# A change to a kernel

A Trainium2 kernel in raw Bass. Each change is traced through the code before it is run; then its result is given, and at the end why.

## The inputs

From the reference program:

~~~python
kernel_name = 'mk_xattn_ffn_d2_seqx_r8_6f5bc6'
~~~

The reference program's inputs, by name, type and shape:

~~~text
x: float32 [4, 256, 256]
ctx_2048: float32 [4, 512, 256]
mask_BxS2_ik0: int32 [4, 512]
L0_xattn_Wq: float32 [256, 256]
L0_xattn_bq: float32 [256]
L0_xattn_Wk: float32 [256, 256]
L0_xattn_bk: float32 [256]
L0_xattn_Wv: float32 [256, 256]
L0_xattn_bv: float32 [256]
L0_xattn_Wo: float32 [256, 256]
L0_xattn_bo: float32 [256]
L0_xattn_ln_gamma: float32 [256]
L0_xattn_ln_beta: float32 [256]
L0_xattn_residual_scale: float32 []
L0_ffn_w_router: float32 [8, 256]
L0_ffn_wg: float32 [8, 640, 256]
L0_ffn_wu: float32 [8, 640, 256]
L0_ffn_wd: float32 [8, 256, 640]
L0_ffn_sg: float32 [2, 640, 256]
L0_ffn_su: float32 [2, 640, 256]
L0_ffn_sd: float32 [2, 256, 640]
L1_xattn_Wq: float32 [256, 256]
L1_xattn_bq: float32 [256]
L1_xattn_Wkv: float32 [256, 512]
L1_xattn_bkv: float32 [512]
L1_xattn_Wp: float32 [256, 256]
L1_xattn_bp: float32 [256]
L1_ffn_Wr: float32 [256, 8]
L1_ffn_Wg: float32 [8, 256, 176]
L1_ffn_Wu: float32 [8, 256, 176]
L1_ffn_Wd: float32 [8, 176, 256]
L1_ffn_Sg: float32 [256, 704]
L1_ffn_Su: float32 [256, 704]
L1_ffn_Sd: float32 [704, 256]
L1_ffn_Wsg: float32 [256, 1]
~~~

## The kernel

This version passes the check below. Parts that the changes do not touch are left out, as marked.

~~~python
import math
from contextlib import ExitStack
import concourse.bass as bass
from concourse import mybir
F32 = mybir.dt.float32
F32R = mybir.dt.float32r
BF16 = mybir.dt.bfloat16
F16 = mybir.dt.float16
I32 = mybir.dt.int32
ALU = mybir.AluOpType
ACT = mybir.ActivationFunctionType
AX = mybir.AxisListType
P = 128
BATCH, SEQ, KEYS, D = 4, 256, 512, 256
# ... lines 15 to 17 left out
KT = KEYS // P
# ... lines 19 to 35 left out
        self.ring, self.ahead, self.before, self.after = ring, ahead, before, after
        self.reach, self.last = ring // steps, NE + before + after - 1
# ... lines 38 to 84 left out
    last = None
# ... lines 86 to 112 left out
def norm_block(nc, sh, sem, tag, router, experts, dram):
    with ExitStack() as ctx:
        def sb(name, shape, dt=F32):
            return ctx.enter_context(nc.sbuf_tensor(f"{name}_{tag}", shape, dt))
# ... lines 117 to 255 left out
def attention0_block(nc, sh, dram, sem):
# ... lines 257 to 262 left out
    with ExitStack() as ctx:
        def sb(name, shape, dt=F32):
            return ctx.enter_context(nc.sbuf_tensor(name, shape, dt))
# ... lines 266 to 278 left out
        values = sb("values", [P, KT, H, ROW])
        exp_max_now = sb("exp_max_now", [P, KT])
        probs = [sb(f"probs{i}", [P, 4, W]) for i in range(KT)]
# ... lines 282 to 286 left out
        ctx_in, ctx_hi_done, ctx_split, clip_turn = sem("ctx_in"), sem("ctx_hi_done"), sem("ctx_split"), sem("clip_turn")
# ... lines 288 to 293 left out
        with nc.Block() as block:
            @block.sync
            def _(sp):
                sp.dma_start(sh.x[:, :, :], dram["x"]).then_inc(x_in, 16)
                sp.dma_start(weights_raw[:, 0:CUT], dram["weights"][:, 0:CUT]).then_inc(w0_in, 16)
                sp.dma_start(ctx_raw[:, :, :], dram["ctx"][0]).then_inc(ctx_in, 16)
# ... lines 300 to 321 left out
                def load_ctx(batch):
                    sp.wait_ge(ctx_split, batch)
                    sp.dma_start(ctx_raw[:, :, :], dram["ctx"][batch % BATCH]).then_inc(ctx_in, 16)
# ... lines 325 to 334 left out
                sp.wait_ge(ctx_in, 16 * (BATCH + 2))
            @block.gpsimd
            def _(pool):
# ... lines 338 to 366 left out
                with pool.Fori(0, BATCH) as b:
                    pool.wait_ge(clip_done, 4 * QUADS * b + 2)
                    pool.sem_inc(clip_turn, 1)
                    pool.tensor_copy(exp_max_now[:, :], sh.exp_max[:, bass.ds(b * KT, KT), 0]).then_inc(max_set, 1)
                    pool.wait_ge(max_set, b + 1)
                    for g in range(QUADS):
                        group = QUADS * b + g
                        for i in range(KT):
# ... lines 375 to 382 left out
            def _(pe):
# ... lines 384 to 390 left out
                def fill_values(pair):
                    for kt in range(2 * pair, 2 * pair + 2):
                        rows = slice(kt * P, (kt + 1) * P)
                        last = three_pass(
                            pe, proj[0][:, kt % 2 * D:(kt % 2 + 1) * D],
# ... lines 396 to 404 left out
                def weigh(group, quad, i):
                    pe.wait_ge(clip_done, 4 * group + i + 3)
                    for h in range(4):
                        last = pe.matmul(out[quad % 2][h * ROW:(h + 1) * ROW, 0:W],
                                         values[:, i, quad * 4 + h, :],
                                         probs[i][:, h, :], start=i == 0, stop=i == KT - 1, skip_group_check=True)
# ... lines 411 to 423 left out
                pe.wait_ge(ctx_split, 1)
# ... lines 425 to 435 left out
                with pe.Fori(0, BATCH) as b:
                    for g in range(QUADS):
                        group, n = QUADS * b + g, 2 * b + g // 2 + 2
                        batch = (b + 1) % BATCH
                        for i in range(3):
                            pe.wait_ge(exp_done, 4 * group + i + 2)
                            scores(g, i + 1)
                            if g % 2 == 1 and i == 0:
# ... lines 444 to 449 left out
                                if g == 1:
                                    pe.wait_ge(ctx_split, b + 2)
# ... lines 452 to 478 left out
            def _(act):
# ... lines 480 to 502 left out
                with act.Fori(0, BATCH) as b:
                    for g in range(QUADS):
                        group, par = QUADS * b + g, g % 2
                        for i in range(KT):
# ... lines 507 to 517 left out
            def _(dve):
# ... lines 519 to 541 left out
                def split(n):
                    dve.tensor_copy(ctx_hi[:, :, :], ctx_raw[:, :, :]).then_inc(ctx_hi_done, 1)
                    dve.wait_ge(ctx_hi_done, n + 1)
                    dve.tensor_tensor(ctx_lo[:, :, :], ctx_raw[:, :, :], ctx_hi[:, :, :].bitcast(F32),
                                      ALU.subtract).then_inc(ctx_split, 1)
# ... lines 547 to 555 left out
                dve.wait_ge(ctx_in, 16)
# ... lines 557 to 583 left out
                with dve.Fori(0, BATCH) as b:
                    for g in range(QUADS):
# ... lines 586 to 590 left out
                        if g == 0:
                            take_values(1, 2 * b + 2)
                            dve.wait_ge(ctx_in, 16 * b + 32)
# ... lines 594 to 599 left out
def project_block(nc, sh, sem, tag, name):
    with ExitStack() as ctx:
        def sb(n, shape, dt=F32):
            return ctx.enter_context(nc.sbuf_tensor(f"{n}_{tag}", shape, dt))
# ... lines 604 to 676 left out
class Experts:
    def __init__(self, nc, ctx, sem, ffn):
        w, S, tag = ffn.width, ffn.ring, ffn.name
        def sb(n, shape, dt=F32):
            return ctx.enter_context(nc.sbuf_tensor(f"{n}_{tag}", shape, dt))
# ... lines 682 to 711 left out
def experts_block(nc, sh, dram, sem, own, out=None, ctx_early=None):
# ... lines 713 to 725 left out
    with ExitStack() as ctx:
        def sb(n, shape, dt=F32):
            return ctx.enter_context(nc.sbuf_tensor(f"{n}_{tag}", shape, dt))
# ... lines 729 to 758 left out
        def nth(step, it=0):
# ... lines 760 to 1004 left out
                    hidden(u, u, max(u - 1, 0))
                    for step in range(L):
                        if u == UA - 2 * (L - step) + 1:
                            low(step, (KA + step) % S)
                    if u == UA - 2:
                        rows_low(0, 0)
                for half in range(2):
                    add(half, UA - 1 + half)
                dve.wait_ge(added, NT)
                dve.sem_inc(y_read, 2)
                with dve.Fori(0, TILES // G) as it:
                    for l in range(GK):
                        v, tile, s = it * GK + l, it * G + l // K, (KA + l + L) % S
                        dve.wait_ge(silu_done, v + UA + 1)
                        dve.tensor_tensor(third(hid, l), third(silu, l), pair[l % 3][0:w, TILE:2 * TILE],
                                          ALU.mult).then_inc(mul_done, 1)
                        rows_hidden_low(l - 1, v + UA - 1)
                        low(v + L, s)
                        if l % K == TURN:
                            rows_low(l // K + 1, tile + 1)
                rows_hidden_low(V - 1, UA + V - 1)
                dve.wait_ge(hid_ready, HA + V)
                for u in range(UB):
                    hidden(u, UA + V + u, DA + V + max(u - 1, 0))
                    step = V + u // 2 + L
                    if u % 2 == 0 and step < V + KB:
                        low(step, (KA + step) % S)
                    if UB - 5 <= u < UB - 1 and not out:
                        mix(u - UB + 5)
                if out:
                    mix(0)
                    mix(1)
                dve.wait_ge(mixed, 4 * TQ if out else 8 * TQ)
                add(0, DA + V + UB - 1)
                add(1, DA + V + UB)
                dve.wait_ge(added, 2 * NT)
                if out:
                    mix(2)
                    mix(3)
                    dve.wait_ge(mixed, 8 * TQ)
def keys_queries1_block(nc, sh, dram, sem):
    KH = KT * H
    TH = NT * H
    TB = H // 4
    STEPS = 11
    TURNS = BATCH * 2 * TB
    QTURNS = TH // 16
    with ExitStack() as ctx:
        def sb(n, shape, dt=F32):
            return ctx.enter_context(nc.sbuf_tensor(f"{n}_k1", shape, dt))
        ctx_hi, ctx_lo = sb("ctx_hi", [P, C, KEYS], F32R), sb("ctx_lo", [P, C, KEYS], F32R)
        ctx_raw = [sh.heads[:, b * NT // 2:(b + 1) * NT // 2, :].rearrange("p t d -> p (t d)").rearrange(
            "p (c n) -> p c n", c=C) for b in range(2)]
        room = sh.q_stack[:, :, :].rearrange("p a n -> p (a n)").bitcast(F32).rearrange("p (i n) -> p i n", i=4)
        keys, scaled, parts = (room[:, i, :].rearrange("p (h d) -> p h d", d=HD) for i in range(1, 4))
        stage, stage_int = sh.q_stage[:, 0:KH, :, :], sh.q_stage[:, KH:2 * KH, :, :]
        scale, inverse, rest = sb("scale", [P, KH]), sb("inverse", [P, KH]), sb("rest", [P, KH])
        values = sh.values
        ones, bias_parts = sb("ones", [2, P], F32R), sb("bias_parts", [2, 3 * D], F32R)
        bias = sh.rows[0:2, ROWS["bq1"]:ROWS["bq1"] + 3 * D]
        queries = sh.heads[:, :, :].rearrange("p t (h d) -> p (t h) d", h=H)
        q_inverse = sb("q_inverse", [P, TH])
        q_ints = sh.q_stack[:, :, :].rearrange("p a (h x d) -> p (a h) x d", h=2, x=4)
        stats, aggr = sb("stats", [P, NT, 6]), sb("aggr", [P, NT, 2])
        rstd, xn, minus_mean = sb("rstd", [P, NT]), sh.values[:, NK - NT:NK, :], sb("minus_mean", [P, NT])
        kv = ctx.enter_context(nc.psum_tensor("kv", [P, KT, 2 * D], F32))
        turn = [ctx.enter_context(nc.psum_tensor(f"turn{i}_k1", [P, 8 * P], BF16)) for i in range(2)]
        xt_banks = [ctx.enter_context(nc.psum_tensor(f"xt_bank{n}_k1", [P, 512], F32)) for n in range(2)]
        xt_banks += [tile[:, :].bitcast(F32) for tile in turn]
        kv_keys = kv[:, :, 0:D].rearrange("p k (h d) -> p k h d", d=HD)
        q_bank = kv[:, :, :].rearrange("p k (h d) -> p (k h) d", d=HD)
        ctx_in, ctx_hi_done, ctx_split = sh.ctx_in, sem("ctx_hi_k1"), sem("ctx_split_k1")
        kv_done, kv_read, dve_step = sem("kv_done"), sem("kv_read"), sem("dve_step_k1")
        ints_ready, ints_staged, stage_set = sem("ints_ready_k1"), sem("ints_staged_k1"), sem("stage_set")
        stage_done, turned, stacked = sem("stage_done_k1"), sem("turned_k1"), sem("stacked_k1")
        inverse_ready, parts_set, bias_set, mean_ready = (
            sem("inverse_ready"), sem("parts_set"), sem("bias_set"), sh.mean_ready)
        q_done, q_read, staged, v_most_ready, v_scale_step = (
            sem(n) for n in ("q_done", "q_read", "staged_q1", "v_most_ready", "v_scale_step"))
        with nc.Block() as block:
# ... lines 1085 to 1091 stand in the diff
                def thrice(tile):
                    return tile[:, :].unsqueeze(2).to_broadcast([P, KH, 3])
                def inverse_parts(batch):
                    pool.wait_ge(inverse_ready, batch + 1)
                    pool.wait_ge(turned, batch * 2 * TB + 1)
                    pool.tensor_copy(stage_int[:, :, 3, 0:3], thrice(inverse)).then_inc(parts_set, 1)
                    pool.wait_ge(parts_set, 4 * batch + 5)
                    pool.tensor_tensor(rest[:, :], inverse[:, :], stage_int[:, :, 3, 0], ALU.subtract).then_inc(parts_set, 1)
                    pool.wait_ge(parts_set, 4 * batch + 6)
                    pool.tensor_copy(stage_int[:, :, 3, 3:6], thrice(rest)).then_inc(parts_set, 1)
                    pool.wait_ge(parts_set, 4 * batch + 7)
                    pool.tensor_tensor(stage_int[:, :, 3, 6:9], thrice(rest), stage_int[:, :, 3, 3:6],
                                       ALU.subtract).then_inc(parts_set, 1)
                pool.sem_inc(parts_set, 4)
                pool.memset(stage[:, :, 3, :], 0.0).then_inc(stage_set, 1)
                pool.memset(stage_int[:, :, 3, :], 0.0).then_inc(stage_set, 1)
                pool.wait_ge(stage_set, 2)
                for batch in range(1, BATCH):
                    pool.wait_ge(ctx_in, 16 * batch + 16)
                    pool.wait_ge(kv_done, KT * batch + 1)
                    pool.tensor_scalar(ctx_hi[:, :, :], ctx_raw[batch % 2], 1.0, 0.0, ALU.mult,
                                       ALU.add).then_inc(ctx_hi_done, 1)
                    pool.wait_ge(ctx_hi_done, batch + C)
                    pool.tensor_tensor(ctx_lo[:, :, :], ctx_raw[batch % 2], ctx_hi[:, :, :].bitcast(F32),
                                       ALU.subtract).then_inc(ctx_split, 1)
                    if batch == 1:
                        pool.memset(sh.v_int[:, :, :, HD:], 0.0).then_inc(stage_set, 1)
                    inverse_parts(batch - 1)
                inverse_parts(BATCH - 1)
                pool.wait_ge(stage_done, BATCH)
                pool.wait_ge(ints_staged, BATCH + 1)
                pool.memset(q_ints[:, :, 3, :], 0.0).then_inc(stage_set, 1)
                pool.wait_ge(v_most_ready, 1)
                pool.partition_all_reduce(sh.v_scale[:, :], sh.v_inverse[:, :], P, bass.bass_isa.ReduceOp.max).then_inc(
                    v_scale_step, 1)
                pool.wait_ge(v_scale_step, 1)
                pool.tensor_scalar(sh.v_scale[:, :], sh.v_scale[:, :], 1.0 / 127.0, 1e-8, ALU.mult,
                                   ALU.max).then_inc(v_scale_step, 1)
                pool.wait_ge(turned, TURNS + 1)
                pool.memset(sh.q_stage[:, :, 3, :], 0.0).then_inc(stage_set, 1)
                pool.wait_ge(stage_set, 5)
                pool.wait_ge(v_scale_step, 2)
            @block.tensor
            def _(pe):
                pe.sem_inc(kv_done, 1)
                pe.sem_inc(turned, 1)
                def add_bias(out, lo, hi, start=True, stop=False):
                    return pe.matmul(out, ones[:, :], bias_parts[:, lo:hi], start=start, stop=stop, skip_group_check=True)
                def project(batch):
                    first = isinstance(batch, int)
                    pe.wait_ge(ctx_split, batch + 1)
                    pe.wait_ge(kv_read, 2 * batch + 2)
                    if not first:
                        for kt in range(KT):
                            add_bias(kv[:, kt, :], D, 3 * D)
                    for kt in range(KT):
# ... lines 1148 to 1159 stand in the diff
                        add_bias(kv[:, t // 2, (t % 2) * D:(t % 2 + 1) * D], 0, D, t % 2 == 0)
                    for t in range(NT):
                        cols, out = slice(t * P, (t + 1) * P), kv[:, t // 2, (t % 2) * D:(t % 2 + 1) * D]
                        last = three_pass(pe, out, lambda c: (sh.xt_hi[:, c, cols], sh.xt_lo[:, c, cols]),
                                          lambda c: weight(sh, "q1", c), start=False, stop=True, check=False)
                        if t % 4 == 3:
                            last.then_inc(q_done, 1)
                def turn_keys(b):
                    pe.wait_ge(sh.lo_ready, 4 * 2 * C)
                    pe.wait_ge(stage_done, b + 1)
                    pe.wait_ge(ints_staged, b + 2)
                    pe.wait_ge(parts_set, 4 * b + 8)
                    for n in range(2 * TB):
                        pe.wait_ge(stacked, b * 2 * TB + n + 1)
                        for j in range(2 * KT):
                            hp, kt = 2 * (n % TB) + j // KT, j % KT
                            at = kt * H + 2 * hp
                            last = pe.transpose(turn[n % 2][:, j * P:(j + 1) * P],
                                                (stage, stage_int)[n // TB][:, at:at + 2, :, :].rearrange("p h a d -> p (h a d)"),
                                                sh.ident_bf[:, :])
                        last.then_inc(turned, 1)
                project(0)
                transpose_split_pe(pe, sh, 3, xn, xt_banks)
                with pe.Fori(0, BATCH - 1) as b:
                    project(b + 1)
                    turn_keys(b)
                project_queries()
                turn_keys(BATCH - 1)
                pe.wait_ge(stage_set, 4)
                for n in range(QTURNS):
                    pe.wait_ge(staged, n // (QTURNS // 2) + 1)
                    pe.wait_ge(stacked, TURNS + n + 1)
                    for j in range(8):
                        pair = 8 * n + j
                        last = pe.transpose(turn[n % 2][:, j * P:(j + 1) * P],
                                            q_ints[:, 2 * pair:2 * pair + 2, :, :].rearrange("p h a d -> p (h a d)"),
                                            sh.ident_bf[:, :])
                    last.then_inc(turned, 1)
            @block.scalar
            def _(act):
                act.wait_ge(ctx_in, 16)
                for c in range(C):
                    act.activation(ctx_hi[:, c, :], ctx_raw[0][:, c, :], ACT.Copy).then_inc(ctx_hi_done, 1)
                act.activation(ones[:, :], sh.ident[0:2, :], ACT.Copy, bias=1.0, scale=0.0).then_inc(bias_set, 1)
                act.activation(bias_parts[:, :], bias, ACT.Copy).then_inc(bias_set, 1)
                norm_act(act, sh, 3, rstd)
                act.wait_ge(mean_ready, 3)
                for t in range(NT):
                    act.activation(xn[:, t, :], sh.x[:, t, :], ACT.Identity, scale=rstd[:, t:t + 1],
                                   bias=minus_mean[:, t:t + 1]).then_inc(sh.xn_ready, 1)
                    if t == 0:
                        act.wait_ge(bias_set, 3)
                        act.activation(bias_parts[0:1, :], bias[0:1, :], ACT.Copy).then_inc(bias_set, 1)
                transpose_split_act(act, sh, 3, xt_banks)
                act.sem_inc(stacked, 2)
                with act.Fori(0, BATCH) as b:
                    act.wait_ge(ints_ready, b + 1)
                    act.wait_ge(turned, b * 2 * TB + 1)
                    act.activation(stage_int[:, :, 0:3, :], scaled[:, :, :].unsqueeze(2).to_broadcast([P, KH, 3, HD]),
                                   ACT.Copy).then_inc(ints_staged, 1)
                    for n in range(2 * TB):
                        act.wait_ge(turned, b * 2 * TB + n + 2)
                        pair = 2 * (n % TB)
                        act.activation((sh.k_stack, sh.ki_stack)[n // TB][:, pair:pair + 2, bass.ds(b * KEYS, KEYS)],
                                       turn[n % 2][:, :].rearrange("p (h k) -> p h k", h=2),
                                       ACT.Copy).then_inc(stacked, 1)
                act.wait_ge(ctx_split, BATCH)
                for n in range(QTURNS):
                    act.wait_ge(turned, TURNS + n + 2)
                    act.activation(sh.q_stack[:, 8 * n:8 * n + 8, :], turn[n % 2][:, :].rearrange("p (h k) -> p h k", h=8),
                                   ACT.Copy).then_inc(stacked, 1)
                act.wait_ge(stacked, 2 + TURNS + QTURNS)
            @block.vector
            def _(dve):
                def over(tile):
                    return tile[:, :].unsqueeze(2).to_broadcast([P, KH, HD])
                def by_tile(tile):
                    return tile.rearrange("p (k h) d -> p k h d", k=KT)
                step = Chain(dve, sh)
                dve.sem_inc(ints_staged, 1)
# ... lines 1240 to 1243 left out
                last.then_inc(ctx_split, 1)
# ... lines 1245 to 1247 left out
                dve.wait_ge(bias_set, 2)
                dve.tensor_tensor(bias_parts[:, :], bias, bias_parts[:, :].bitcast(F32), ALU.subtract).then_inc(bias_set, 1)
                def make_keys(b):
# ... lines 1251 to 1257 left out
                    for half in range(2):
                        own = slice(half * KT // 2, (half + 1) * KT // 2)
                        dve.wait_ge(kv_done, b * KT + half * KT // 2 + KT // 2 + 1)
                        key_step(dve.tensor_reduce(scale[:, :].rearrange("p (k h) -> p k h", k=KT)[:, own, :],
# ... lines 1262 to 1267 left out
                    own = values[:, b * KT:(b + 1) * KT, :] if isinstance(b, int) else values[:, bass.ds(b * KT, KT), :]
                    dve.tensor_copy(own, kv[:, :, D:2 * D]).then_inc(kv_read, 1)
# ... lines 1270 to 1272 left out
                    own = sh.k_scale[:, b * KT:(b + 1) * KT, :] if isinstance(b, int) else sh.k_scale[:, bass.ds(b * KT, KT), :]
                    key_step(dve.tensor_copy(own, scale[:, :].rearrange("p (k h) -> p k h", k=KT)))
# ... lines 1275 to 1289 left out
                dve.wait_ge(ctx_split, BATCH)
# ... lines 1291 to 1313 left out
def attention1_block(nc, sh, sem):
# ... lines 1315 to 1323 left out
    with ExitStack() as ctx:
        def sb(n, shape, dt=F32):
            return ctx.enter_context(nc.sbuf_tensor(f"{n}_a1", shape, dt))
# ... lines 1327 to 1365 left out
        with nc.Block() as block:
            @block.tensor
            def _(pe):
                def look_scores(n, heads):
                    (p, half), fill = pair_half(n // UNITS), ("look", n)
                    t, kc = half * HALF + n % UNITS // KT, n % KT
# ... lines 1372 to 1409 left out
                def sums(first, part):
                    group = first // CHUNKS
                    pe.wait_ge(exp_done, 2 * first + 4)
                    if first % CHUNKS == 0 and part == 0 and group:
                        pe.wait_ge(out_taken, group)
                    for i in range(2):
                        for h in range(2):
                            rows = slice((2 * i + h) * ROW, (2 * i + h + 1) * ROW)
                            last = pe.matmul(out[rows, part * 256:(part + 1) * 256], sum_col[:, :],
                                             exps[(first + i) % EXPS][:, h, part * 256:(part + 1) * 256],
                                             start=first % CHUNKS == 0 and part == 0, stop=False, skip_group_check=True)
                    last.then_inc(sums_done, 1)
                def weigh(first):
                    group, c = first // CHUNKS, first % CHUNKS
                    pe.wait_ge(round_done, first + 2)
                    for shifted in (True, False) if c % 8 == 6 else (True,):
                        for i in range(2):
                            for h in range(2):
# ... lines 1428 to 1430 left out
                                last = pe.matmul(out[rows, :],
                                                 sh.v_int[:, c + i, head, :] if shifted else v_sums[:, c // 8, i, head, :],
                                                 rounded[(first + i) % ROUNDED][:, h, :] if shifted else back[:, :],
# ... lines 1434 to 1468 left out
            def _(pool):
# ... lines 1470 to 1504 left out
                for i in range(KT):
# ... lines 1506 to 1508 left out
                pool.wait_ge(v_ready, KT)
# ... lines 1510 to 1533 left out
            def _(act):
                act.wait_ge(init, 5)
                for i in range(KT):
# ... lines 1537 to 1560 left out
            def _(dve):
                def reduce(n):
                    at = place["look", n]
                    dve.wait_ge(look_done, at + 1)
                    dve.tensor_reduce(most[n // UNITS % 2][:, n % UNITS // KT, :, n % KT], look[bank_of["look", n]][:, :, :], AX.X,
# ... lines 1566 to 1604 left out
def build_program(nc, dram, out):
    with ExitStack() as ctx:
        def sb(name, shape, dt=F32):
            return ctx.enter_context(nc.sbuf_tensor(name, shape, dt))
        def sem(name):
            return ctx.enter_context(nc.semaphore(name))
# ... lines 1611 to 1616 left out
        sh.mean_ready, sh.ctx_in = sem("mean_ready"), sem("ctx_in_k1")
# ... lines 1618 to 1630 left out
        with ExitStack() as first:
            w0_hi = first.enter_context(nc.sbuf_tensor("w0_hi", [P, CUT], F32R))
            w0_lo = first.enter_context(nc.sbuf_tensor("w0_lo", [P, CUT], F32R))
# ... lines 1634 to 1636 left out
            experts = Experts(nc, first, sem, FFN0)
            norm_block(nc, sh, sem, "n1", "r0", experts, dram)
            experts_block(nc, sh, dram, sem, experts, ctx_early=sh.ctx_in)
        with ExitStack() as second:
            def sb2(name, shape, dt=F32):
                return second.enter_context(nc.sbuf_tensor(name, shape, dt))
# ... lines 1643 to 1707 left out
~~~

## The check

Each version is built for the chip and then run in the instruction-level simulator with its race detector on. The run must end, and the outputs must be finite and agree with the reference within bounds. A version can fail by a data race, a semaphore race, a deadlock, NaN or inf, wrong values, a read of memory that it has not written, or a refusal by the build. The simulator fills memory that was never written with NaN and refuses most reads of bytes that still belong to an earlier tile.

## Change 1, to the kernel above

~~~diff
--- before.py
+++ after.py
@@ -1085,7 +1085,8 @@
             @block.sync
             def _(sp):
                 for b in range(2, BATCH):
-                    sp.wait_ge(ctx_split, b)
+                    sp.wait_ge(ctx_split, b - 1)
+                    sp.wait_ge(ctx_in, 16 * b)
                     sp.dma_start(ctx_raw[b % 2], dram["ctx"][b]).then_inc(ctx_in, 16)
             @block.gpsimd
             def _(pool):
@@ -1148,12 +1149,11 @@
                         rows = slice(kt * P, (kt + 1) * P)
                         last = three_pass(pe, kv[:, kt, :], lambda c: (ctx_hi[:, c, rows], ctx_lo[:, c, rows]),
                                           lambda c: weight(sh, "kv1", c), start=first, stop=not first, check=False)
-                        if not first:
-                            last.then_inc(kv_done, 1)
-                    if first:
-                        pe.wait_ge(bias_set, 4)
-                        for kt in range(KT):
-                            add_bias(kv[:, kt, :], D, 3 * D, start=False, stop=True).then_inc(kv_done, 1)
+                        if first and kt == 0:
+                            pe.wait_ge(bias_set, 4)
+                        if first:
+                            last = add_bias(kv[:, kt, :], D, 3 * D, start=False, stop=True)
+                        last.then_inc(kv_done, 1)
                 def project_queries():
                     pe.wait_ge(kv_read, 2 * BATCH + 2)
                     for t in range(NT):
~~~

### Trace

1. The hunks, in order.
 - Sync queue: for b = 2, 3 the wait on `ctx_split` falls from b to b - 1, and a wait on `ctx_in` >= 16·b is added before the DMA into `ctx_raw[b % 2]`.
 - `project`, first batch: the `bias_set` >= 4 wait moves inside the kt loop at kt = 0. The bias matmul into `kv[:, kt, :]` follows each tile's three-pass product, and `kv_done` rises once per kt.
 - `project`, other batches: `last.then_inc(kv_done, 1)` still fires once per kt, only written unconditionally.

2. Which reads must finish before the b = 2 DMA? It overwrites `ctx_raw[0]`, the first half of `sh.heads` (BATCH·SEQ/P = 8 tiles, so 4·256 = 1024 floats per partition, equal to C·KEYS = 2·512). Batch 0 is read by ACT in `act.activation(ctx_hi[:, c, :], ctx_raw[0][:, c, :], ACT.Copy)` and by VectorE in the low-part subtraction, whose lines are left out except for `last.then_inc(ctx_split, 1)`. `project(0)` waits `ctx_split` >= 0 + 1 and then reads both `ctx_hi` and `ctx_lo`, so value 1 stands for the finished split of batch 0. The subtraction needs `ctx_hi`, so ACT's reads of the raw half precede it. The new wait is `ctx_split` >= 1, which is the needed point for this half.

3. Can value 1 come from Pool instead? Pool's first increment is for batch 1, after `pool.wait_ge(kv_done, KT * batch + 1)` = 5. `kv_done` is 1 from `pe.sem_inc` plus four from `project(0)`, and `project(0)` itself waits for `ctx_split` >= 1. The first increment is therefore always VectorE's.

4. The b = 3 DMA overwrites `ctx_raw[1]`. Batch 1 is read there by Pool in `tensor_scalar` and then in `tensor_tensor`. Pool waits `ctx_hi_done` >= 1 + 2 = 3 between them, and the `tensor_tensor` raises `ctx_split` to 2. The sync queue waits `ctx_split` >= 2. The Trainium skill's GPSIMD page says completion requires all eight cores, so the increment covers every partition's reads. The next increment, to 3, comes from the same Pool loop after `kv_done` >= 9, hence after `project(1)`, which waits for `ctx_split` >= 2. Value 2 is unambiguous.

5. Do two DMAs now share `ctx_in` in flight? This is the real hazard of loosening the wait. The Trainium skill's DMA page warns that a later DMA's partial increments can fill an earlier DMA's count.
 - b = 2: the added wait is `ctx_in` >= 32. The loop starts at 2 and Pool needs 32 for batch 1, so batches 0 and 1 are loaded before, through `ctx_early=sh.ctx_in`. Both are whole before DMA 2 is issued.
 - b = 3: the wait is 48, reached only with all 16 of DMA 2. DMA 3 then carries it to 64.
 Pool's waits are 32, 48 and 64 for batches 1, 2 and 3. If Pool reaches its wait for 32 late and finds, say, 40, the first 32 are still exactly the two early loads, because the sync queue saw 32 before it issued. The new wait closes the question. ACT's wait for 16 cannot be met by DMA 2, since DMA 2 needs `ctx_split` 1, which needs ACT's own `ctx_hi`.

6. Could the new waits form a cycle? DMA 2 needs the early loads and VectorE's split. DMA 3 needs DMA 2 and Pool's batch 1, which needs `ctx_in` 32 and `kv_done` 5. Neither depends on a later DMA. Pool batch 2 needs 48 from DMA 2, already issued.

7. Does earlier writing of `ctx_raw[0]` meet another user of `sh.heads`? The DMA may now land during the norm phase, before `bias_set` 4. The printed normalisation reads `sh.x` and writes `xn`, which is the tail of `sh.values`; `stats`, `aggr`, `rstd` and `minus_mean` are separate tensors. `queries` covers `sh.heads`, but VectorE has `dve.wait_ge(ctx_split, BATCH)` before the query part, and `project_queries` follows `project(3)` on PE. Split 4 follows Pool's wait for `ctx_in` 64, so both late DMAs have landed. Lines 1245 to 1247 and the norm helpers are left out; no printed line has them touching `sh.heads`.

8. PSUM in `project(0)`. Each `kv[:, kt, :]` is 2·256 fp32 = 2048 bytes, one bank. For kt = 0: the three-pass product with `start=True, stop=False` over all 512 columns, the wait, then bias with `start=False, stop=True` over `bias_parts[:, D:3 * D]`, again 512 columns. Then kt = 1 starts in its own bank. Does a start at kt = 1 clear bank 0's bits? The Trainium skill's PSUM page limits the zero region to the output's own bank, and bank 0's group has ended anyway. The sum is the same, in the same order per bank.

9. Consumers of `kv_done` in batch 0. The values run 1, 2, 3, 4, 5. VectorE's `b * KT + half * KT // 2 + KT // 2 + 1` gives 3 for half 0 and 5 for half 1. At 3, banks 0 and 1 hold product and bias; `own` is slice(0, 2). PE may be writing banks 2 and 3 while VectorE reduces 0 and 1: different banks, no collision. For the middle batch b = 1 the thresholds are 7 and 9, and for b = 3, 15 and 17, as PE adds four each. The copy `kv[:, :, D:2 * D]` reads all four banks, but it comes after the loop whose half 1 waits for 5.

10. Reuse of `ctx_hi` and `ctx_lo`. Pool overwrites them for batch 1 at `kv_done` >= 5. That increment is on kt = 3's bias matmul, which follows kt = 3's product. The TensorE page says matmuls complete in program order, so all operand reads are over. For the other batches the increment on the last three-pass matmul of kt = 3 covers the same.

11. The moved bias wait. `bias_set` goes 1, 2 by ACT, 3 by VectorE after its wait for 2, and 4 by ACT at t = 0 after its wait for 3. Could any of these need PE progress between kt = 0 and kt = 3? Formerly the same wait came before the first `kv_done` increment, and the products ahead of it signalled nothing. PE's published signals before the wait are unchanged, so no new cycle arises. `first` is a Python bool: true for `project(0)`, false for `b + 1` on a register and not evaluated at run time. For non-first batches `last` is the three-pass result, so `then_inc` has a target; in the first it is replaced by `add_bias`'s return. Each instruction gets one increment.

12. Weighing. The riskiest new access is the DMA of batch 2 into `ctx_raw[0]` one split earlier. It is closed by `ctx_split` >= 1 for the batch 0 reads and by `sp.wait_ge(ctx_in, 16 * b)` for the shared semaphore. The `kv_done` rearrangement keeps counts and bank separation. The remaining doubt is an unseen use of `sh.heads` in the norm lines. The forecast is a pass.

Verdict before the run: it passes the check (chance of passing: 92 in 100).

### Result

The version passed the check.

## Why change 1 passed

A near version failed with a semaphore race:

~~~text
SemaphoreRace: Pool (I-3770) waits for semaphore $115 ctx_in_k1 >= 48, which can be met by SP (I-3745) (incremented it to 48) and also by SP (I-3747) (incremented it to 64): on hardware the wait may pass after either.
~~~

From that version to this one:

~~~diff
--- before.py
+++ after.py
@@ -1087,4 +1087,5 @@
                 for b in range(2, BATCH):
                     sp.wait_ge(ctx_split, b - 1)
+                    sp.wait_ge(ctx_in, 16 * b)
                     sp.dma_start(ctx_raw[b % 2], dram["ctx"][b]).then_inc(ctx_in, 16)
             @block.gpsimd
~~~

The easiest break was two loads in flight on `ctx_in`. `sp.wait_ge(ctx_split, b - 1)` permits the batch 3 load once `ctx_split` is 2, raised by Pool's batch 1 split. That says nothing about whether the batch 2 load has landed. Without a further wait, increments of the batch 3 load could help fill Pool's batch 2 threshold, `pool.wait_ge(ctx_in, 16 * batch + 16)` = 48. The message for the near version names this: Pool's wait for `ctx_in_k1 >= 48` can be met by SP (I-3745), to 48, or SP (I-3747), to 64. On a chip Pool could then read `ctx_raw[0]` before all of batch 2 has landed (not run).

The only differing line, `sp.wait_ge(ctx_in, 16 * b)`, holds the batch 3 load until 48, which needs all 16 increments of the batch 2 load. The old `ctx_split` >= 3 gave the same order through Pool, whose batch 2 split raises `ctx_split` to 3 and follows its wait for 48. The buffers stay safe: split 1 ends batch 0's reads of `ctx_raw[0]`, and split 2 ends batch 1's reads of `ctx_raw[1]`.

The deciding rule comes from the message and from the Trainium skill's DMA page: in-flight DMAs sharing a semaphore can fill each other's counts.

The trace in hindsight. The forecast was right. Step 5 decided it: 48 is reached "only with all 16 of DMA 2", so the batch 3 load cannot help meet Pool's wait. Step 6 is false in a detail. It says of the batch 2 load "already issued"; nothing makes Pool's batch 2 wait follow SP's issue. The waits of that load are satisfied by then, so no cycle arises. Steps 2, 5 and 7 leaned on left-out lines: the batch 0 subtraction, the early loads and the norm helpers. The pass settles, for the simulator only, the step 7 doubt about another use of `sh.heads`.

To carry over. When a DMA's wait is moved to an earlier buffer-free signal, check whether the old wait also kept two DMAs on one semaphore from being in flight together, and whether a wait on the previous DMA's full count, or an order after the wait that counts that DMA, replaces it.
